# A change to a kernel

A Trainium2 kernel in raw Bass. Each change is traced through the code before it is run; then its result is given, and at the end why.

## The kernel

This version passes the check below. Parts that the changes do not touch are left out, as marked.

~~~python
import math
from contextlib import ExitStack
import concourse.bass as bass
from concourse import mybir
P = 128
ALU = mybir.AluOpType
ACT = mybir.ActivationFunctionType
AX = mybir.AxisListType
F32 = mybir.dt.float32
BF16 = mybir.dt.bfloat16
U8 = mybir.dt.uint8
I32 = mybir.dt.int32
LN_EPS = 1e-5
NORM_EPS = 1e-12
# ... lines 15 to 19 left out
def gnn_stack(nc, x_d, adj_d, Qw, Qb, Kw, Kb, Vw, Vb, a_rel, Pw, Pb, w_k, w_q, W2, a2, out_d):
    N, D = x_d.shape
    NT = N // P
    H = a_rel.shape[2]
    DM = Qw.shape[1]
    DC = DM // P
    REL = 2
    E = w_k.shape[1]
    HALF = 512
    TW = 2 * HALF
    NB = N // TW
    PARTS = 3
    DA = D + 1
    DX = D + 2
    RING = 16
    BLOCKS = N // HALF
    PER_HEAD = BLOCKS * NT
    SLOTS = 6
    TRIO = 3
    MAIN, DEN = 6, 7
    BLKS = 4
    NINE = PARTS * PARTS
    STAGED = 16
    TB = HALF // P
    HB = NT // 2
# ... lines 45 to 48 left out
    with ctx:
        def sb(name, shape, dt=F32):
            return ctx.enter_context(nc.sbuf_tensor(name, shape, dt))
        big = sb("big", [P, NT * N])
        mask = sb("mask", [P, NT, N], U8)
        x = sb("x_nat", [P, NT, D])
        h = sb("h_nat", [P, NT, DX])
        hT = sb("hT", [P, N])
        work = sb("work", [P, NT, D])
# ... lines 58 to 64 stand in the diff
        op_r = sb("op_r", [P, 2, N], BF16)
        wall = sb("wall", [DA, NQ])
        arel = sb("arel", [P, REL, 2 * DC, H])
        pb = sb("pb", [P, D])
        wkq = sb("wkq", [P, 2 * E])
        w2 = sb("w2", [D, D])
        w2T = sb("w2T", [D, D])
        a12 = sb("a12", [D, 2])
        w2c = sb("w2c", [D, DX])
# ... lines 74 to 80 left out
        vrow = part(2 * N).rearrange("p (b n) -> p b n", b=2)
# ... lines 82 to 88 left out
        tab2 = part(3 * NT).rearrange("p (q t) -> p q t", t=NT)
# ... lines 90 to 93 left out
        SW = 32
# ... lines 95 to 97 left out
        accT = outT[:, 0, :]
        blk = outT[:, 1, :].rearrange("p (b n) -> p b n", b=BLKS)
# ... lines 100 to 110 left out
        out2T = outT[:, 0, :]
        vrow2 = outT[:, 2, :]
        half2 = outT[:, 1, :].rearrange("p (c n) -> p c n", c=BLOCKS)
        W2R = 8
        at[0] = H // 2 * N
        w2ring = part(W2R * N).rearrange("p (r n) -> p r n", r=W2R)
# ... lines 117 to 124 left out
        def home(t):
            return t if t < FIRST else FIRST + (t - FIRST) % ROUND
# ... lines 127 to 132 stand in the diff
        qT, kT = op_l[:, 0, :], op_r[:, 0, :]
        y = sb("y_nat", [P, NT, D])
        wflat = work[:, :, :].rearrange("p t d -> p (t d)")
# ... lines 136 to 143 stand in the diff
        v2 = y[:, :, :]
        den_t = y[:, :, :].rearrange("p t d -> p (t d)").rearrange("p (b n) -> p b n", b=2)
# ... lines 146 to 148 left out
        lhs3 = part(N)
        rden = part(N)
        rdis = part(N)
# ... lines 152 to 162 left out
        ps = ctx.enter_context(nc.psum_tensor("ps", [P, 8, HALF], F32))
# ... lines 164 to 168 left out
        names = """x_in w_in a_in l12_in staged0 staged1 vrow_in0 vrow_in1 vrow2 rows_out out_done ids ids2
            ones dve_chain adj_turned adj_copied ln_var ln_std h_ready h_turned hT_ready
# ... lines 171 to 177 stand in the diff
            mirrored sums z_turned th_in th h3_ready h2_ready beta_ready s2_scaled v_ready h_dot coef_ready
            h_scaled g_turned g_read g_read_b""".split()
# ... lines 180 to 184 left out
        def bc(v, n=D):
            return v.unsqueeze(2).to_broadcast([P, NT, n])
        TILES0 = H * PER_HEAD
        BY_ROW = H * BLOCKS - 2
        UNITS = TILES0 // 4 * 3
        LATER = [("adj", n) for n in range(2 * FIRST, 2 * NT)] + [("value", t) for t in range(NT)]
        ORDER = []
# ... lines 192 to 195 left out
        VISITS = -(-len(ORDER) // TRIO)
# ... lines 197 to 279 left out
        for jt in range(1, NT):
# ... lines 281 to 308 left out
        def _(pool):
# ... lines 310 to 327 left out
            pool.wait_ge(s["h_turned"], 1)
# ... lines 329 to 332 left out
            def normalise(n):
                i0 = n % BLOCKS * HALF
                pool.wait_ge(s["main_free"], n + 1)
                pool.wait_ge(rrow_in[n % 2], 16 * (n // 2 + 1))
                dst = accT[:, i0:i0 + HALF] if n < BLOCKS else blk[:, n % BLKS, :]
                pool.tensor_tensor(dst, blk[:, n % BLKS, :], rrow[:, n % 2, :], ALU.mult).then_inc(s["normed"], 1)
# ... lines 339 to 342 left out
            for k in range(TILES0):
# ... lines 344 to 352 left out
                if k % PER_HEAD == 40 and head + 1 < H:
                    if head + 1 == EARLY:
                        pool.wait_ge(s["vals_read"], NT)
# ... lines 356 to 370 stand in the diff
                    pool.wait_ge(s["logs"], 2 * k + 2)
                    pool.tensor_tensor(wB[:, u, :], wB[:, u, :], wA[:, u, :], ALU.subtract).then_inc(s["ratio"], 1)
                if k >= 1:
                    u = (k - 1) % NW
                    pool.wait_ge(s["l2"], k)
                    pool.tensor_tensor(wD[:, u, :], wD[:, u, :], wC[:, u, :], ALU.subtract).then_inc(s["art"], 1)
            hf = h[:, :, 0:D]
            pool.wait_ge(s["beta_ready"], 1)
            pool.tensor_tensor(y[:, :, :], z[:, :, 0:D], bc(stat[:, 0, :]), ALU.mult).then_inc(s["s2_scaled"], 1)
            pool.wait_ge(s["v_ready"], 1)
            pool.tensor_tensor(work[:, :, :], hf, y[:, :, :], ALU.mult).then_inc(s["h_dot"], 1)
            pool.wait_ge(s["coef_ready"], 1)
            pool.tensor_tensor(work[:, :, :], hf, bc(stat[:, 4, :]), ALU.mult).then_inc(s["h_scaled"], 1)
        @block.vector
        def _(dve):
            chain = [0]
            def link(ins):
                chain[0] += 1
                ins.then_inc(s["dve_chain"], 1)
                dve.wait_ge(s["dve_chain"], chain[0])
            def ts(out, in_, s1, s2, o0, o1=None):
                if o1 is None:
                    return dve.tensor_scalar(out, in_, s1, None, o0)
                return dve.tensor_scalar(out, in_, s1, s2, o0, o1)
            def tt(out, a, b, op):
                return dve.tensor_tensor(out, a, b, op)
            roots = [0]
            def root(dst, var, of=slice(0, NT)):
                ts(stat[:, 4, of], var, 1.0, None, ALU.mult).then_inc(s["ln_var"], 1)
# ... lines 400 to 449 left out
            dve.tensor_copy(wall[:, :], ps[0:DA, 7, 0:NQ]).then_inc(s["wall_ready"], 1)
# ... lines 451 to 491 left out
            for dst, src in ((wide_l, slot_l), (wide_r, slot_r)):
                dve.tensor_copy(dst, src.unsqueeze(2).to_broadcast([P, NT, P // SW, SW])).then_inc(s["slots_built"], 1)
# ... lines 494 to 498 left out
            def select(k):
# ... lines 500 to 502 left out
                if k < PER_HEAD and k % NT == 0:
                    dve.wait_ge(s["adj_copied"], 2 * TB * (k // NT + 1))
                dve.copy_predicated(ring[:, k % RING, :], mask[:, jt, i0:i0 + HALF], ps[:, slot("tile", k), :])\
                    .then_inc(s["selected"], 1)
            def reciprocal_row(n):
# ... lines 508 to 510 left out
                dve.reciprocal(rden0[:, b, :], rden0[:, 2 + b, :]).then_inc(s["rden_ready"], 1)
            def add_block(n):
                i0 = n % BLOCKS * HALF
                dve.wait_ge(s["normed"], n + 1)
                if n >= 2 * BLOCKS:
                    dve.wait_ge(s["added"], n - 2 * BLOCKS + 1)
                dve.tensor_tensor(accT[:, i0:i0 + HALF], accT[:, i0:i0 + HALF], blk[:, n % BLKS, :], ALU.add)\
# ... lines 518 to 524 stand in the diff
                    reciprocal_row(k // NT - 1)
                if k % NT == 12 and BLOCKS <= k // NT - 2 < BY_ROW:
                    add_block(k // NT - 2)
                if k == TILES0 // 2:
                    dve.wait_ge(s["l12_in"], 16 * 7)
# ... lines 530 to 575 stand in the diff
                q_part = kq_part[:, c, :].rearrange("p (t e) -> p t e", t=NT)[:, :, E:2 * E]
                dve.tensor_copy(q_slot[:, :, n * E:(n + 1) * E], q_part)
                r = dve.tensor_copy(q_slot[:, :, P // 2 + n * E:P // 2 + (n + 1) * E], q_part)
            r.then_inc(s["q_slots"], 1)
            link(tt(kq_rem, kq, kq, ALU.mult))
            link(dve.reduce_sum(stat[:, 0:2, :].rearrange("p a t -> p (a t)"), kq_rem.rearrange("p (m e) -> p m e", e=E), AX.X))
            dve.reduce_max(small[:, 0:2], stat[:, 0:2, :].rearrange("p a t -> p (a t)").rearrange("p (t w) -> p w t", w=2),
                           AX.X).then_inc(s["mx_done"], 1)
            dve.wait_ge(s["big_ready"], 1)
            link(dve.reduce_max(small[0:1, 2:4], ps[0:1, 6, 0:2 * P].rearrange("p (w n) -> p w n", w=2), AX.X))
            tt(small[0:1, 4:5], small[0:1, 2:3], small[0:1, 3:4], ALU.mult).then_inc(s["big_b"], 1)
            dve.wait_ge(s["kq_t"], 1)
            dve.tensor_copy(qT[0:E2, :].rearrange("p (b n) -> p b n", b=2), psb[0:E2, 0:2, :]).then_inc(s["kq_ready"], 1)
            dve.wait_ge(s["kq_t"], 2)
            dve.tensor_copy(kT[0:E2, 0:TW], psb[0:E2, 2, :]).then_inc(s["kq_ready"], 1)
            dve.wait_ge(s["big_s"], 1)
            ts(small[:, 6:7], ps[:, 6, 2 * P:2 * P + 1], -1.0, None, ALU.mult).then_inc(s["big_bias"], 1)
            for k in range(n1):
# ... lines 594 to 596 left out
                tt(e, e, mask[:, jt, b * TW:(b + 1) * TW], ALU.mult).then_inc(s["e_masked"], 1)
            def take_y(n, c):
                dve.wait_ge(s["y_turned"], n * BLOCKS + c + 1)
                v = ps[:, c, :].rearrange("p (t d) -> p t d", d=P)
                of = slice(c * TB, (c + 1) * TB)
                per_row = stat[:, 3, of]
                link(dve.reduce_sum(work[:, of, :], v.rearrange("p t (w d) -> p t d w", w=2), AX.X))
                if n == 0:
                    link(dve.reciprocal(per_row, work[:, of, D - 1]))
                    link(tt(Y[0][:, of, 1:D], work[:, of, 0:D - 1], per_row.unsqueeze(2).to_broadcast([P, TB, D - 1]),
                            ALU.mult))
                    link(dve.reduce_sum(stat[:, 2, of], Y[0][:, of, 1:D], AX.X))
                    ts(Y[0][:, of, 0:1].rearrange("p t o -> p (t o)"), stat[:, 2, of], -1.0, None, ALU.mult)\
                        .then_inc(s["y_ready"], 1)
# ... lines 611 to 616 stand in the diff
                if n < 2:
                    dve.wait_ge(s["y_ready"], (n + 1) * BLOCKS)
                    link(dve.scalar_tensor_tensor(x[:, :, :], Y[n], (1.0, 0.5)[n], x[:, :, :], ALU.mult, ALU.add))
            for c in range(BLOCKS):
                of = slice(c * TB, (c + 1) * TB)
# ... lines 622 to 628 left out
            dve.reduce_max(small[:, 0:1], s2v[:, 1, :], AX.X).then_inc(s["mx_done"], 1)
            dve.wait_ge(s["mx_read"], 2)
            dve.reduce_max(small[0:1, 20:21], ps[0:1, 4, 3 * P:4 * P], AX.X).then_inc(s["mxrow"], 1)
            dve.wait_ge(s["mxb"], 2)
            link(dve.tensor_copy(small[:, 40:41], ps[:, 4, 3 * P - 1:3 * P]))
            link(ts(s2v[:, 1, :], s2v[:, 1, :], small[:, 40:41], None, ALU.subtract))
            ts(tab2[:, 1, :], s2v[:, 1, :], 1.0 - SLOPE, None, ALU.mult)
            ts(tab2[:, 2, :], s2v[:, 1, :], SLOPE, None, ALU.mult).then_inc(s["tab_in"], 1)
            dve.wait_ge(s["tab_ready"], 2)
# ... lines 638 to 660 stand in the diff
            dve.wait_ge(s["x2"], 2)
            link(dve.scalar_tensor_tensor(x[:, :, :], work[:, :, :], 1.0, x[:, :, :], ALU.subtract, ALU.add))
            layer_norm("h3_ready")
            dve.wait_ge(s["h3_ready"], 1)
            link(tt(work[:, :, :], h[:, :, 0:D], h[:, :, 0:D], ALU.mult))
            link(dve.reduce_sum(h[:, :, DA:DX].rearrange("p t o -> p (t o)"), work[:, :, :], AX.X))
            for v in range(2):
# ... lines 668 to 674 stand in the diff
            top2 = (1.0 - 1e-5) ** 2
            for k in range(n3 + LAG_M):
# ... lines 677 to 685 left out
                if k < n3:
# ... lines 687 to 690 left out
                    ts(wD[:, u, :], ps[:, 0, :], BALL_EPS, top2, ALU.max, ALU.mult).then_inc(s["den_c"], 1)
# ... lines 692 to 764 left out
        def _(act):
# ... lines 766 to 786 left out
            for kind, t in PROLOGUE:
# ... lines 788 to 800 left out
                elif kind == "tab":
# ... lines 802 to 804 left out
                    act.activation(mT[:, :], ps[:, 7, 0:P], ACT.Copy).then_inc(s["m_copied"], 1)
                elif kind == "slots":
# ... lines 807 to 811 left out
                    act.activation(splitT[:, 2 * HALF:], psb[:, 7, HALF:], ACT.Copy).then_inc(s["split_copied"], 1)
            def main_out(n):
                act.wait_ge(s["products"], (n + 1) * NT // 2)
                if n >= BLKS:
# ... lines 816 to 818 left out
                    else:
                        act.wait_ge(s["added"], m - BLOCKS + 1)
                act.activation(blk[:, n % BLKS, :], ps[:, MAIN, :], ACT.Copy).then_inc(s["main_free"], 1)
            def den_out(n):
                act.wait_ge(s["denned"], (n + 1) * NT // 4)
# ... lines 824 to 829 stand in the diff
                    if kind == "tile":
                        act.wait_ge(s["crossed"], k + 1)
                        act.activation(ps[:, at_slot, :], ps[:, at_slot, :], ACT.Relu, scale=-1.0).then_inc(s["relus"], 1)
                    elif kind == "adj":
                        adj_out(k, at_slot)
# ... lines 835 to 851 stand in the diff
            act.wait_ge(s["big_bias"], 1)
            for k in range(n1):
                (jt, b), p2 = TILES1[k], k % 2
                act.wait_ge(s["e_scores"], k + 1)
                act.activation(eT[:, jt, b * TW:(b + 1) * TW], ps[:, 2 * p2:2 * p2 + 2, :].rearrange("p b n -> p (b n)"),
                               ACT.Exp, bias=small[:, 6:7], scale=1.0 / math.sqrt(E)).then_inc(s["e_exp"], 1)
            def y_out(n, c):
# ... lines 859 to 862 left out
                act.activation(yT[:, c * HALF:(c + 1) * HALF], ps[:, 4 + c, :], ACT.Copy).then_inc(s["y_read"], 1)
            def hT_out(c):
                act.wait_ge(s["hc_turned"], c + 1)
                act.activation(hT[0:DA, c * HALF:(c + 1) * HALF], ps[0:DA, c, :], ACT.Copy).then_inc(s["hTc_ready"], 1)
# ... lines 867 to 878 left out
            act.activation(tab2[:, 1:3, :], tab2[:, 1:3, :], ACT.Exp).then_inc(s["tab_ready"], 1)
            for c in range(BLOCKS):
                act.wait_ge(s["row_bc"], c + 1)
                act.activation(ps[:, c, :], ps[:, c, :], ACT.Relu, bias=small[:, 40:41]).then_inc(s["relus"], 1)
# ... lines 883 to 894 stand in the diff
            act.preload_act_table_set("natural_log_exp_and_others")
# ... lines 896 to 902 stand in the diff
            for k in range(n3 + 2):
                if k < n3:
# ... lines 905 to 924 left out
            act.activation(yT[0:DX, TW:N], ps[0:DX, 6:8, :].rearrange("p b n -> p (b n)"), ACT.Copy).then_inc(s["y_read"], 1)
# ... lines 926 to 929 left out
        def _(pe):
# ... lines 931 to 937 left out
            def weights():
                pe.wait_ge(s["w_in"], 16 * 6)
                for n in range(3):
                    cols = wload[:, n, :].rearrange("k (p c) -> k c p", c=DC) if n < 2 else \
# ... lines 942 to 995 left out
            for kind, t in PROLOGUE:
# ... lines 997 to 1018 left out
                elif kind == "split":
# ... lines 1020 to 1022 left out
                    for c in range(nblk):
                        bank, o = (4, c * P) if c < 8 else (7, HALF + (c - 8) * P)
                        r = pe.transpose(psb[:, bank, o:o + P], flat[:, c * P:(c + 1) * P], identb[:, :])
                    r.then_inc(s["split_turned"], 1)
                else:
                    pe.wait_ge(s["adj_copied"], 2 * FIRST)
                    for bank in range(4):
                        pe.wait_ge(s["slots_built"], bank // 2 + 1)
                        for j in range(8):
                            src = (wide_l, wide_r)[bank // 2][:, bank % 2 * 8 + j, :, :].rearrange("p g r -> p (g r)")
# ... lines 1033 to 1063 left out
            def aggregate(u):
                head, n, jt = u // PER_HEAD, u // NT, u % NT
                pe.wait_ge(s["selected"], u + 2)
                if u % PER_HEAD == 0:
                    pe.wait_ge(s["v_scaled"], head + 1)
                if jt == 0 and n >= 1:
                    pe.wait_ge(s["main_free"], n)
# ... lines 1071 to 1074 left out
            def denominators(u):
                head, n, jt = u // PER_HEAD, u // NT, u % NT
                if jt == 0 and n >= 1:
                    pe.wait_ge(s["den_free"], n)
                for w in range(4):
# ... lines 1080 to 1085 stand in the diff
                    if kind == "tile":
                        raise_floor(k)
                for kind, k in trio(v):
                    if kind == "tile":
                        cross(k)
                    elif kind == "adj":
                        turn_adj(k, free_slot("adj", k))
# ... lines 1093 to 1132 stand in the diff
                r = pe.transpose(psb[0:E2, t // 8, t % 8 * P:(t % 8 + 1) * P], q_slot[:, t, :], identb[:, :])
            r.then_inc(s["kq_t"], 1)
# ... lines 1135 to 1137 left out
            r.then_inc(s["big_ready"], 1)
            pe.wait_ge(s["k_slots"], 2 * len(K_PART))
            for t in range(NT // 2):
                r = pe.transpose(psb[0:E2, 2, t * P:(t + 1) * P], k_slot[:, t, :], identb[:, :])
            r.then_inc(s["kq_t"], 1)
            pe.wait_ge(s["big_b"], 2)
            pe.matmul(ps[:, 6, 2 * P:2 * P + 1], onesf[0:1, :], small[0:1, 5:6], start=True, stop=True).then_inc(s["big_s"], 1)
            pe.wait_ge(s["kq_ready"], 2)
            for k in range(n1 + LAG_E):
                if k < n1:
# ... lines 1148 to 1150 left out
                    for w in range(2):
                        r0 = w * P // 2
                        m = pe.matmul(ps[:, 2 * p2 + w, :], qT[r0:r0 + ER, jt * P:(jt + 1) * P],
                                      kT[r0:r0 + ER, b * HALF:(b + 1) * HALF], start=True, stop=True)
                    m.then_inc(s["e_scores"], 1)
# ... lines 1156 to 1161 stand in the diff
                            jt = TILES1[mm - 1 + w // 2][0]
                            m = pe.matmul(ps[SW * w:SW * (w + 1), 4 + c, :], h[:, jt, 1 + SW * (w % 2):1 + SW * (w % 2 + 1)],
# ... lines 1164 to 1187 left out
            pe.wait_ge(s["wall_ready"], 2)
            for n in range(1, APPS):
                for c in range(BLOCKS):
                    pe.wait_ge(s["y_read"], (n - 1) * BLOCKS + c + 1)
                    for jp in range(NT // 2):
                        if c == 0:
                            for b in {1: {0: (0, 1), 2: (2,), 4: (3,)}}.get(n, {2: (3,)}).get(jp, ()):
                                turn_y(n - 1, b)
                            pe.wait_ge(s["y_ready"], (n - 1) * BLOCKS + jp * 2 // TB + 1)
# ... lines 1197 to 1217 left out
            pe.transpose(ps[0:1, 4, 3 * P:4 * P], small[:, 0:1], ident[:, :]).then_inc(s["mx_read"], 1)
            pe.wait_ge(s["mxrow"], 2)
# ... lines 1220 to 1252 stand in the diff
            pe.wait_ge(s["g_read"], 1)
            pe.wait_ge(s["g_read_b"], 1)
            turn(0, lambda t: g3[:, 1, t, :], DX, s["g_turned"])
            pe.wait_ge(s["g_read"], 3)
            pe.wait_ge(s["g_read_b"], 3)
            for k in range(n3 + LAG_S):
                if k < n3:
                    for bank, rhs, sem, read in ((0, rden, s["den"], s["den_c"]), (1, rdis, s["dis"], s["dis_c"])):
# ... lines 1261 to 1265 left out
                        r.then_inc(sem, 1)
# ... lines 1267 to 1310 left out
~~~

## The check

Each version is built for the chip and then run in the instruction-level simulator with its race detector on. The run must end, and the outputs must be finite and agree with the reference within bounds. A version can fail by a data race, a semaphore race, a deadlock, NaN or inf, wrong values, a read of memory that it has not written, or a refusal by the build. The simulator fills memory that was never written with NaN and refuses most reads of bytes that still belong to an earlier tile.

## Change 1, to the kernel above

~~~diff
--- before.py
+++ after.py
@@ -58,7 +58,7 @@
         ident = sb("ident", [P, P])
         identb = sb("identb", [P, P], BF16)
         onesf = sb("onesf", [P, P])
-        fold2 = sb("fold2", [P, D + 1])
+        fold2 = sb("fold2", [P, D + 2])
         stat = sb("stat", [P, 8, NT])
         small = sb("small", [P, 64])
         op_l = sb("op_l", [P, 2, N], BF16)
@@ -127,6 +127,11 @@
         def landed(t):
             return 16 * (1 if t < FIRST else (t - FIRST) // ROUND + 1)
         eT = big[:, :].rearrange("p (t n) -> p t n", t=NT)
+        spare = [vrow[:, n // 2, n % 2 * TW:(n % 2 + 1) * TW] for n in range(4)]
+        sq1, sq2, yr = [spare[n].rearrange("p (t d) -> p t d", t=NT) for n in range(3)]
+        cent = arel[0:D, :, :, :].rearrange("p r c h -> p (r c h)")
+        GROUPS = slice(0, NT - TB), slice(NT - TB, NT)
+        y_mean, y_prod = small[:, 24:24 + NT], small[:, 8:8 + NT]
         Q_PART, K_PART = (0, 0, 0, 1, 1, 2), (0, 1, 2, 0, 1, 0)
         ER = len(Q_PART) * E
         E2 = P // 2 + ER
@@ -136,8 +141,8 @@
         yflat = y[:, :, :].rearrange("p t d -> p (t d)")
         hT2 = hT[:, 0:N // 2]
         KQ = NT * 2 * E
-        kq, kq_rem = wflat[:, 0:KQ], wflat[:, KQ:2 * KQ]
-        kq_part = wflat[:, 2 * KQ:2 * KQ + 3 * KQ // 2].bitcast(BF16).rearrange("p (c n) -> p c n", c=PARTS)
+        kq, kq_rem = spare[3][:, 0:KQ], spare[3][:, KQ:2 * KQ]
+        kq_part = spare[3][:, 2 * KQ:2 * KQ + 3 * KQ // 2].bitcast(BF16).rearrange("p (c n) -> p c n", c=PARTS)
         q_slot = yflat[:, 0:NT * E2 // 2].bitcast(BF16).rearrange("p (t e) -> p t e", t=NT)
         k_slot = hT[:, N // 2:N // 2 + NT * E2 // 4].bitcast(BF16).rearrange("p (t e) -> p t e", t=NT // 2)
         yT = hT
@@ -171,7 +176,7 @@
             w_turned w_copied wa_done wall_ready s_done mx_done mx_read mxrow mxb tab_in tab_ready split_ready
             split_turned split_copied m_turned m_copied m_out vw_done vw_ready vp_done vp_read vals_done vals_read slots_built slots_turned slots_in v_scaled
             based crossed relus floored selected products denned main_free den_free den_dma den_in rden_ready rden_dma rrow_in0 rrow_in1 normed added
-            last_den last_rows acc_rows out_turned fold_ready x_ready q_slots k_slots kq_parts centered squared h_copied kq_ready kqn_done big_ready kq_t big_b big_s
+            last_den last_rows acc_rows out_turned fold_ready x_ready q_slots k_slots kq_parts relu_ready squared means scaled x_back wkq_ready cent_done h_copied kq_ready kqn_done big_ready kq_t big_b big_s
             big_bias e_scores e_exp e_masked e_products y_read y_turned y_ready y_products wh_done
             wh_ready s2_done hc_ready hc_turned hTc_ready row_bc gated products2 denned2 half2_out acc2_out den2_out den2_turned
             x2 den dis den_c dis_c logs ratio un l1 l2 art scl scl_e wgt wm3 turned3
@@ -356,15 +361,19 @@
                     scale_values(head + 1)
                 if k % NT == 14 and 0 <= k // NT - 2 < BY_ROW:
                     normalise(k // NT - 2)
-            pool.wait_ge(s["h_ready"], 2)
-            pool.tensor_copy(h[:, :, 0:D], work[:, :, :]).then_inc(s["h_copied"], 1)
+            pool.wait_ge(s["means"], 1)
+            pool.tensor_tensor(h[:, :, 0:D], yr, bc(y_mean), ALU.subtract).then_inc(s["h_copied"], 1)
             pool.memset(k_slot[:, :, ER:P // 2], 0.0)
+            pool.wait_ge(s["h_copied"], 1)
+            pool.wait_ge(s["scaled"], 1)
+            pool.tensor_tensor(h[:, :, 0:D], h[:, :, 0:D], bc(stat[:, 2, :]), ALU.mult).then_inc(s["h_copied"], 1)
             pool.wait_ge(s["kq_parts"], 1)
             k_part = kq_part.rearrange("p c (b w j e) -> p c w b j e", b=NB, w=2, e=2 * E)
             for w in range(2):
                 for n, c in enumerate(K_PART):
                     pool.tensor_copy(k_slot.rearrange("p (b j) e -> p b j e", b=NB)[:, :, :, w * P // 2 + n * E:w * P // 2 + (n + 1) * E],
                                      k_part[:, c, w, :, :, 0:E]).then_inc(s["k_slots"], 1)
+            pool.tensor_tensor(x[:, :, :], work[:, :, :], bc(stat[:, 7, :]), ALU.add).then_inc(s["x_back"], 1)
             for k in range(n3 + 1):
                 if k < n3:
                     u = k % NW
@@ -518,7 +527,11 @@
                     .then_inc(s["added"], 1)
             dve.wait_ge(s["ids2"], 2)
             link(tt(fold2[:, 0:D], ident[:, 0:D], ident[:, D:2 * D], ALU.add))
-            dve.reduce_sum(fold2[:, D:D + 1], ident[:, 0:P:32], AX.X).then_inc(s["fold_ready"], 1)
+            ts(fold2[:, 0:D], fold2[:, 0:D], -1.0 / D, None, ALU.add)
+            dve.memset(fold2[:, D:DA], 1.0 / D)
+            for w in range(2):
+                ts(cent[:, w * D:(w + 1) * D], ident[0:D, 0:D], -1.0 / D, None, ALU.add)
+            dve.reduce_sum(fold2[:, DA:DX], ident[:, 0:P:32], AX.X).then_inc(s["fold_ready"], 1)
             for k in range(TILES0):
                 select(k)
                 if k % NT == 15 and 0 <= k // NT - 1 < BY_ROW:
@@ -530,46 +543,68 @@
                     dve.wait_ge(s["adj_turned"], 2 * NT)
                     dve.memset(h[:, :, D:DA], 1.0)
                     link(tt(x[:, :, :], x[:, :, :], pb[:, :].unsqueeze(1).to_broadcast([P, NT, D]), ALU.add))
+                    link(dve.reduce_sum(stat[:, 0, :], x[:, :, :], AX.X))
+                    ts(stat[:, 7, :], stat[:, 0, :], 1.0 / D, None, ALU.mult)
+                    link(dve.scalar_tensor_tensor(work[:, :, :], bc(stat[:, 0, :]), -1.0 / D, x[:, :, :], ALU.mult, ALU.add))
+            acc = ps[:, 0:4, 0:TB * DA].rearrange("p b (t d) -> p b t d", d=DA)
+            dve.wait_ge(s["acc_rows"], 1)
+            link(tt(work.rearrange("p (b t) d -> p b t d", t=TB), work.rearrange("p (b t) d -> p b t d", t=TB), acc[:, :, :, 0:D],
+                    ALU.add))
+            mean = stat[:, 7, :].rearrange("p (b t) -> p b t", t=TB)
+            link(tt(mean, mean, acc[:, :, :, D], ALU.add))
+            dve.wait_ge(s["cent_done"], 1)
+            dve.tensor_copy(wkq[:, :], ps[:, 4, D:D + 2 * E]).then_inc(s["wkq_ready"], 1)
             dve.wait_ge(s["w_turned"], 2)
             dve.tensor_copy(w2T[:, :], ps[0:D, 4, 0:D]).then_inc(s["w_copied"], 1)
             dve.tensor_copy(w2c[:, 0:D], w2[:, :])
-            dve.wait_ge(s["last_den"], 1)
-            link(dve.reciprocal(small[:, 48:56], ps[:, 3, 0:8]))
-            dve.wait_ge(s["acc_rows"], 1)
-            link(tt(x[:, :, :], x[:, :, :], ps[:, 0:2, :].rearrange("p b (t d) -> p (b t) d", d=D), ALU.add))
-            dve.wait_ge(s["last_rows"], 1)
-            link(tt(work[:, 8:NT, :], ps[:, 2, :].rearrange("p (t d) -> p t d", d=D),
-                    small[:, 48:56].unsqueeze(2).to_broadcast([P, 8, D]), ALU.mult))
-            link(tt(x[:, 8:NT, :], x[:, 8:NT, :], work[:, 8:NT, :], ALU.add))
-            dve.wait_ge(s["wa_done"], 2)
-            dve.tensor_copy(w2c[:, D:DX], ps[0:D, 4, D:DX]).then_inc(s["wall_ready"], 1)
-            link(dve.reduce_sum(stat[:, 0, :], x[:, :, :], AX.X))
-            dve.scalar_tensor_tensor(work[:, :, :], bc(stat[:, 0, :]), -1.0 / D, x[:, :, :], ALU.mult, ALU.add)\
-                .then_inc(s["centered"], 1)
-            dve.wait_ge(s["centered"], 1)
-            link(ts(y[:, :, :], work[:, :, :], 0.0, None, ALU.max))
-            link(dve.reduce_sum(stat[:, 3, :], y[:, :, :], AX.X))
-            dve.wait_ge(s["squared"], 1)
-            dve.scalar_tensor_tensor(work[:, :, :], bc(stat[:, 3, :]), -1.0 / D, y[:, :, :], ALU.mult, ALU.add)\
-                .then_inc(s["centered"], 1)
-            link(dve.reduce_sum(stat[:, 1, :], h[:, :, 0:D], AX.X))
-            link(ts(stat[:, 1, :], stat[:, 1, :], NORM_EPS ** 2 / D, LN_EPS * NORM_EPS ** 2, ALU.mult, ALU.add))
+            def add_rows(n):
+                bank, t0 = 4 + n, NT - 2 * TB + n * TB
+                rden = small[:, 48 + n * TB:48 + (n + 1) * TB]
+                dve.wait_ge(s["last_den"], n + 1)
+                link(dve.reciprocal(rden, ps[:, 5 + 2 * n, 0:TB]))
+                dve.wait_ge(s["last_rows"], n + 1)
+                for t in range(t0, t0 + TB):
+                    j = t - t0
+                    r = dve.scalar_tensor_tensor(work[:, t, :], ps[:, bank, j * DA:j * DA + D], rden[:, j:j + 1], work[:, t, :],
+                                                 ALU.mult, ALU.add)
+                link(r)
+                of = GROUPS[n]
+                ts(yr[:, of, :], work[:, of, :], 0.0, None, ALU.max).then_inc(s["relu_ready"], 1)
+                rows = ps[:, bank, 0:TB * DA].rearrange("p (t d) -> p t d", d=DA)[:, :, D]
+                link(tt(rden, rden, rows, ALU.mult))
+                link(tt(stat[:, 7, t0:t0 + TB], stat[:, 7, t0:t0 + TB], rden, ALU.add))
+            add_rows(0)
+            of = GROUPS[0]
+            dve.wait_ge(s["relu_ready"], 1)
+            dve.reduce_sum(stat[:, 0, of], yr[:, of, :], AX.X)
             dve.wait_ge(s["squared"], 2)
-            link(dve.reduce_sum(stat[:, 3, :], y[:, :, :], AX.X))
+            dve.reduce_sum(stat[:, 1, of], sq1[:, of, :], AX.X)
+            dve.reduce_sum(stat[:, 3, of], sq2[:, of, :], AX.X)
+            add_rows(1)
+            of = GROUPS[1]
+            dve.wait_ge(s["relu_ready"], 2)
+            link(dve.reduce_sum(stat[:, 0, of], yr[:, of, :], AX.X))
+            ts(y_mean, stat[:, 0, :], 1.0 / D, None, ALU.mult).then_inc(s["means"], 1)
+            dve.wait_ge(s["means"], 1)
+            tt(y_prod, y_mean, stat[:, 0, :], ALU.mult)
+            dve.wait_ge(s["squared"], 4)
+            link(dve.reduce_sum(stat[:, 1, of], sq1[:, of, :], AX.X))
+            ts(stat[:, 1, :], stat[:, 1, :], NORM_EPS ** 2 / D, LN_EPS * NORM_EPS ** 2, ALU.mult, ALU.add)
+            link(dve.reduce_sum(stat[:, 3, of], sq2[:, of, :], AX.X))
+            link(tt(stat[:, 3, :], stat[:, 3, :], y_prod, ALU.subtract))
             link(tt(stat[:, 1, :], stat[:, 1, :], stat[:, 3, :], ALU.max))
             root(stat[:, 2, :], stat[:, 1, :])
-            tt(work[:, :, :], work[:, :, :], bc(stat[:, 2, :]), ALU.mult).then_inc(s["h_ready"], 1)
-            dve.wait_ge(s["h_turned"], 2)
-            dve.tensor_copy(hT2[:, 0:HALF], ps[:, 0, :]).then_inc(s["hT_ready"], 1)
-            dve.wait_ge(s["h_copied"], 1)
+            dve.memset(q_slot[:, :, ER:P // 2], 0.0).then_inc(s["scaled"], 1)
+            dve.wait_ge(s["wa_done"], 2)
+            dve.tensor_copy(w2c[:, D:DX], ps[0:D, 5, 5 * D:5 * D + 2]).then_inc(s["wall_ready"], 1)
             dve.wait_ge(s["kqn_done"], 1)
-            link(dve.tensor_copy(kq.rearrange("p (u w e) -> p w u e", w=2, e=2 * E),
-                                 ps[:, 4:6, 0:KQ // 2].rearrange("p w (u e) -> p w u e", e=2 * E)))
+            link(tt(kq.rearrange("p (u w e) -> p w u e", w=2, e=2 * E),
+                    ps[:, 6:8, 0:KQ // 2].rearrange("p w (u e) -> p w u e", e=2 * E),
+                    stat[:, 2, :].rearrange("p (u w) -> p w u", w=2).unsqueeze(3).to_broadcast([P, 2, NT // 2, 2 * E]), ALU.mult))
             link(dve.tensor_copy(kq_part[:, 0, :], kq))
             link(tt(kq_rem, kq, kq_part[:, 0, :], ALU.subtract))
             link(dve.tensor_copy(kq_part[:, 1, :], kq_rem))
             link(tt(kq_rem, kq_rem, kq_part[:, 1, :], ALU.subtract))
-            dve.memset(q_slot[:, :, ER:P // 2], 0.0)
             dve.tensor_copy(kq_part[:, 2, :], kq_rem).then_inc(s["kq_parts"], 1)
             dve.wait_ge(s["kq_parts"], 1)
             for n, c in enumerate(Q_PART):
@@ -611,6 +646,7 @@
                 else:
                     tt(Y[n][:, of, :], work[:, of, :], per_row.unsqueeze(2).to_broadcast([P, TB, D]), ALU.mult)\
                         .then_inc(s["y_ready"], 1)
+            dve.wait_ge(s["x_back"], 1)
             for n in range(APPS - 1):
                 for c in range(BLOCKS):
                     take_y(n, c)
@@ -638,23 +674,27 @@
             tt(v2.rearrange("p (b t) d -> p b t d", b=BLOCKS), wh[:, :, :, 0:D],
                tab2[:, 2, :].rearrange("p (b t) -> p b t", b=BLOCKS).unsqueeze(3).to_broadcast([P, BLOCKS, TB, D]), ALU.mult)\
                 .then_inc(s["wh_ready"], 1)
-            for jt in range(NT):
-                for b in range(NB):
-                    if jt == 0:
-                        dve.wait_ge(s["vrow2"], 2 * b + 2)
+            def join_halves(c):
+                dve.wait_ge(s["half2_out"], c + 1)
+                dve.tensor_tensor(out2T[0:D, c * HALF:(c + 1) * HALF], ps[0:D, c, :], half2[0:D, c, :], ALU.add)\
+                    .then_inc(s["acc2_out"], 1)
+            for b in range(NB):
+                dve.wait_ge(s["vrow2"], 2 * b + 2)
+                for jt in range(NT):
                     if jt >= W2R:
-                        dve.wait_ge(s["denned2"], (jt - W2R) // 4 * BLOCKS + 2 * b + 2)
+                        dve.wait_ge(s["denned2"], b * NT // 2 + (jt - W2R) // 4 * 2 + 2)
+                    if b == 1 and jt == 6:
+                        join_halves(0)
+                        join_halves(1)
                     dve.scalar_tensor_tensor(w2ring[:, jt % W2R, b * TW:(b + 1) * TW], vrow2[:, b * TW:(b + 1) * TW],
                                              tab2[:, 1, jt:jt + 1], mask[:, jt, b * TW:(b + 1) * TW], ALU.max, ALU.mult)\
                         .then_inc(s["gated"], 1)
-            for c in range(BLOCKS):
-                dve.wait_ge(s["half2_out"], c + 1)
-                dve.tensor_tensor(out2T[0:D, c * HALF:(c + 1) * HALF], ps[0:D, c, :], half2[0:D, c, :], ALU.add)\
-                    .then_inc(s["acc2_out"], 1)
-            dve.wait_ge(s["den2_turned"], 1)
+            join_halves(2)
+            join_halves(3)
+            dve.wait_ge(s["den2_turned"], 2)
             link(dve.reduce_sum(stat[:, 2, :], ps[:, 4:8, :].rearrange("p b (t w r) -> p (b t) w r", w=4, r=32)[:, :, :, 0], AX.X))
             link(dve.reciprocal(stat[:, 3, :], stat[:, 2, :]))
-            dve.wait_ge(s["out_turned"], 1)
+            dve.wait_ge(s["out_turned"], 2)
             link(tt(y[:, :, :], ps[:, 0:2, :].rearrange("p b (t d) -> p (b t) d", d=D), bc(stat[:, 3, :]), ALU.mult))
             ts(work[:, :, :], y[:, :, :], 0.0, None, ALU.min).then_inc(s["x2"], 1)
             link(dve.scalar_tensor_tensor(x[:, :, :], y[:, :, :], 0.0, x[:, :, :], ALU.max, ALU.add))
@@ -668,7 +708,7 @@
                 dve.memset(g3[:, v, :, D + v:D + v + 1], 1.0)
                 r = dve.tensor_copy(g3[:, v, :, D + 1 - v:D + 2 - v], h[:, :, DA:DX])
             r.then_inc(s["h_ready"], 1)
-            for dst, bank, sem, n in ((lhs3, 0, s["h_turned"], 3), (rden, 4, s["g_turned"], 1), (rdis, 0, s["g_turned"], 2)):
+            for dst, bank, sem, n in ((lhs3, 0, s["h_turned"], 4), (rden, 4, s["g_turned"], 1), (rdis, 0, s["g_turned"], 2)):
                 dve.wait_ge(sem, n)
                 dve.tensor_copy(dst[0:DX, 0:TW], ps[0:DX, bank:bank + 2, :].rearrange("p b n -> p (b n)"))\
                     .then_inc(s["g_read"], 1)
@@ -824,6 +864,14 @@
                 if n >= 2:
                     act.wait_ge(s["den_dma"], 16 * (n - 1))
                 act.activation(den_t[:, n % 2, :], ps[:, DEN, :], ACT.Copy).then_inc(s["den_free"], 1)
+            def square(dst, src, n):
+                act.wait_ge(s["relu_ready"], n + 1)
+                act.activation(dst[:, GROUPS[n], :], src[:, GROUPS[n], :], ACT.Square).then_inc(s["squared"], 1)
+            def turned_out(bank, cols, n):
+                act.wait_ge(s["h_turned"], n + 2)
+                o = bank * HALF - n * HALF // 2 + cols.start
+                act.activation(hT2[:, o:o + cols.stop - cols.start], ps[:, bank, cols], ACT.Copy)\
+                    .then_inc(s["hT_ready"], 1)
             for v in range(LAST):
                 for kind, k in trio(v):
                     at_slot = slot(kind, k)
@@ -835,17 +883,20 @@
                     else:
                         values_out(k)
                 for u in range(units(v), units(v + 1)):
-                    if u % 12 == 10:
+                    if u % 12 == (11 if u == UNITS - 1 else 10):
                         main_out(u // 12)
-                    if u % 12 == 11:
+                    if u == UNITS - 2:
                         den_out(u // 12)
-            act.wait_ge(s["centered"], 1)
-            act.activation(h[:, :, 0:D], work[:, :, :], ACT.Square).then_inc(s["squared"], 1)
-            act.wait_ge(s["centered"], 2)
-            act.activation(y[:, :, :], work[:, :, :], ACT.Square).then_inc(s["squared"], 1)
+                        square(sq1, work, 0)
+                    elif u % 12 == 11 and u < UNITS - 1:
+                        den_out(u // 12)
+            square(sq2, yr, 0)
+            turned_out(0, slice(0, HALF), 0)
+            turned_out(1, slice(0, HALF // 2), 0)
+            turned_out(2, slice(0, HALF // 2), 1)
+            square(sq1, work, 1)
+            square(sq2, yr, 1)
             root(2)
-            act.wait_ge(s["h_turned"], 2)
-            act.activation(hT2[:, HALF:2 * HALF], ps[:, 1, :], ACT.Copy).then_inc(s["hT_ready"], 1)
             act.wait_ge(s["big_b"], 1)
             act.activation(small[0:1, 5:6], small[0:1, 4:5], ACT.Sqrt, scale=1.0 / E).then_inc(s["big_b"], 1)
             act.preload_act_table_set("natural_log_exp_and_others")
@@ -883,12 +934,13 @@
                 act.wait_ge(s["relus"], TILES0 + c + 1)
                 act.activation(vrow2[:, c * HALF:(c + 1) * HALF], ps[:, c, :], ACT.Exp, scale=SLOPE - 1.0)\
                     .then_inc(s["vrow2"], 1)
-            for c in range(BLOCKS):
-                act.wait_ge(s["products2"], (NT // 2 - 1) * BLOCKS + c + 1)
-                act.activation(half2[0:D, c, :], ps[D:2 * D, c, :], ACT.Copy).then_inc(s["half2_out"], 1)
-            for c in range(BLOCKS):
-                act.wait_ge(s["denned2"], (NT // 4 - 1) * BLOCKS + c + 1)
-                act.activation(hT[:, c * HALF:(c + 1) * HALF], ps[:, 4 + c, :], ACT.Copy).then_inc(s["den2_out"], 1)
+            for b in range(NB):
+                for c in (2 * b, 2 * b + 1):
+                    act.wait_ge(s["products2"], b * NT + NT - 2 + c % 2 + 1)
+                    act.activation(half2[0:D, c, :], ps[D:2 * D, c, :], ACT.Copy).then_inc(s["half2_out"], 1)
+                for c in (2 * b, 2 * b + 1):
+                    act.wait_ge(s["denned2"], b * NT // 2 + NT // 2 - 2 + c % 2 + 1)
+                    act.activation(hT[:, c * HALF:(c + 1) * HALF], ps[:, 4 + c, :], ACT.Copy).then_inc(s["den2_out"], 1)
             act.wait_ge(s["x2"], 1)
             act.activation(work[:, :, :], work[:, :, :], ACT.Exp).then_inc(s["x2"], 1)
             root(7)
@@ -896,7 +948,7 @@
             act.wait_ge(s["h3_ready"], 1)
             for v in range(2):
                 act.activation(g3[:, v, :, 0:D], h[:, :, 0:D], ACT.Copy, scale=-2.0).then_inc(s["h2_ready"], 1)
-            for dst, bank, sem, n in ((lhs3, 2, s["h_turned"], 3), (rden, 6, s["g_turned"], 1), (rdis, 2, s["g_turned"], 2)):
+            for dst, bank, sem, n in ((lhs3, 2, s["h_turned"], 4), (rden, 6, s["g_turned"], 1), (rdis, 2, s["g_turned"], 2)):
                 act.wait_ge(sem, n)
                 act.activation(dst[0:DX, TW:N], ps[0:DX, bank:bank + 2, :].rearrange("p b n -> p (b n)"), ACT.Copy)\
                     .then_inc(s["g_read_b"], 1)
@@ -1080,6 +1132,37 @@
                     m = pe.matmul(ps[32 * w:32 * (w + 1), DEN, :], q0[:, head, jt + w:jt + w + 1].to_broadcast([P, 32]),
                                   ring[:, (u + w) % RING, :], start=(jt == 0), stop=(jt == NT - 4))
                 m.then_inc(s["denned"], 1)
+            PAIRS = [range(g.start // 2, g.stop // 2) for g in GROUPS]
+            def earlier_heads():
+                pe.wait_ge(s["selected"], TILES0 - 2)
+                pe.wait_ge(s["fold_ready"], 1)
+                pe.wait_ge(s["added"], BY_ROW - BLOCKS)
+                for t in range(NT):
+                    m = pe.matmul(ps[:, t // TB, t % TB * DA:(t % TB + 1) * DA], accT[:, t * P:(t + 1) * P], fold2[:, 0:DA],
+                                  start=True, stop=True)
+                m.then_inc(s["acc_rows"], 1)
+                pe.wait_ge(s["selected"], TILES0 - 1)
+                pe.wait_ge(s["l12_in"], 16 * 7)
+                pe.matmul(ps[:, 4, D:D + 2 * E], cent[:, :], wkq[0:D, :], start=True, stop=True).then_inc(s["cent_done"], 1)
+                pe.transpose(ps[0:D, 4, 0:D], w2[:, :], ident[0:D, 0:D]).then_inc(s["w_turned"], 1)
+            def fold_den(n):
+                pe.wait_ge(s["den_free"], BY_ROW + n + 1)
+                for j in range(TB):
+                    m = pe.matmul(ps[:, 5 + 2 * n, j:j + 1], den_t[:, (BY_ROW + n) % 2, j * P:(j + 1) * P],
+                                  fold2[:, DA:DX], start=True, stop=True)
+                m.then_inc(s["last_den"], 1)
+            def fold_rows(n):
+                pe.wait_ge(s["main_free"], BY_ROW + n + 1)
+                for j in range(TB):
+                    m = pe.matmul(ps[:, 4 + n, j * DA:(j + 1) * DA], blk[:, (BY_ROW + n) % BLKS, j * P:(j + 1) * P],
+                                  fold2[:, 0:DA], start=True, stop=True)
+                m.then_inc(s["last_rows"], 1)
+            def turn_pairs(n):
+                pe.wait_ge(s["relu_ready"], n + 1)
+                for u in PAIRS[n]:
+                    r = pe.transpose(ps[:, u // TB, u % TB * P:(u % TB + 1) * P], yr.rearrange("p t d -> p (t d)")[:, u * P:(u + 1) * P],
+                                     ident[:, :])
+                r.then_inc(s["h_turned"], 1)
             pe.wait_ge(s["vp_read"], BLOCKS)
             for v in range(LAST):
                 for kind, k in trio(v - 1):
@@ -1093,40 +1176,32 @@
                     else:
                         values(k)
                 for u in range(units(v), units(v + 1)):
+                    if u >= UNITS - 3:
+                        u = UNITS - 3 + (u - UNITS + 5) % 3
                     if u % 3 < 2:
                         aggregate(4 * (u // 3) + 2 * (u % 3))
                     else:
                         denominators(4 * (u // 3))
-            pe.wait_ge(s["selected"], TILES0)
-            pe.wait_ge(s["fold_ready"], 1)
-            pe.wait_ge(s["l12_in"], 16 * 7)
-            pe.transpose(ps[0:D, 4, 0:D], w2[:, :], ident[0:D, 0:D]).then_inc(s["w_turned"], 1)
-            pe.wait_ge(s["added"], BY_ROW - BLOCKS)
-            for t in range(NT):
-                m = pe.matmul(ps[:, t // 8, t % 8 * D:(t % 8 + 1) * D], accT[:, t * P:(t + 1) * P], fold2[:, 0:D],
-                              start=True, stop=True)
-            m.then_inc(s["acc_rows"], 1)
-            pe.wait_ge(s["den_free"], BY_ROW + 2)
-            for c in range(8):
-                m = pe.matmul(ps[:, 3, c:c + 1], den_t[:, c // 4, c % 4 * P:(c % 4 + 1) * P], fold2[:, D:D + 1],
-                              start=True, stop=True)
-            m.then_inc(s["last_den"], 1)
-            pe.wait_ge(s["main_free"], BY_ROW + 2)
-            for c in range(8):
-                m = pe.matmul(ps[:, 2, c * D:(c + 1) * D], blk[:, (BY_ROW + c // 4) % BLKS, c % 4 * P:(c % 4 + 1) * P],
-                              fold2[:, 0:D], start=True, stop=True)
-            m.then_inc(s["last_rows"], 1)
-            pe.wait_ge(s["w_copied"], 4)
-            pe.matmul(ps[0:D, 4, D:DX], w2T[:, :], a12[:, :], start=True, stop=True).then_inc(s["wa_done"], 1)
-            pe.wait_ge(s["h_ready"], 2)
-            for u in range(NT // 2):
-                r = pe.transpose(ps[:, u // TB, u % TB * P:(u % TB + 1) * P], wflat[:, u * P:(u + 1) * P], ident[:, :])
-            r.then_inc(s["h_turned"], 1)
-            pe.wait_ge(s["hT_ready"], 4)
-            for u in range(NT // 2):
-                for w in range(2):
-                    m = pe.matmul(ps[:, 4 + w, u * 2 * E:(u + 1) * 2 * E], hT2[w * D:(w + 1) * D, u * P:(u + 1) * P],
-                                  wkq[w * D:(w + 1) * D, :], start=True, stop=True)
+                if v == VISITS:
+                    earlier_heads()
+                elif v == VISITS + 1:
+                    pe.wait_ge(s["selected"], TILES0)
+                    fold_den(0)
+                    pe.wait_ge(s["w_copied"], 4)
+                    pe.wait_ge(s["wkq_ready"], 1)
+                    fold_rows(0)
+            turn_pairs(0)
+            fold_den(1)
+            pe.matmul(ps[0:D, 5, 5 * D:5 * D + 2], w2T[:, :], a12[:, :], start=True, stop=True).then_inc(s["wa_done"], 1)
+            fold_rows(1)
+            turn_pairs(1)
+            pe.wait_ge(s["wkq_ready"], 1)
+            for n in range(2):
+                pe.wait_ge(s["hT_ready"], 4 + n)
+                for u in PAIRS[n]:
+                    for w in range(2):
+                        m = pe.matmul(ps[:, 6 + w, u * 2 * E:(u + 1) * 2 * E], hT2[w * D:(w + 1) * D, u * P:(u + 1) * P],
+                                      wkq[w * D:(w + 1) * D, :], start=True, stop=True)
             m.then_inc(s["kqn_done"], 1)
             pe.wait_ge(s["q_slots"], 1)
             for t in range(NT):
@@ -1156,6 +1231,8 @@
                 mm = k - LAG_E
                 if mm >= 1 and mm % 2:
                     pe.wait_ge(s["e_masked"], mm + 1)
+                    if mm == 1:
+                        pe.wait_ge(s["h_copied"], 2)
                     b = TILES1[mm][1]
                     for c in (2 * b, 2 * b + 1):
                         for w in range(4):
@@ -1220,33 +1297,38 @@
             pe.matmul(ps[:, 4, 3 * P - 1:3 * P], onesf[0:1, :], small[0:1, 20:21], start=True, stop=True).then_inc(s["mxb"], 1)
             row_scores(2)
             row_scores(3)
+            def turn_out(b):
+                pe.wait_ge(s["den2_out"], 2 * b + 2)
+                for t in range(b * HB, (b + 1) * HB):
+                    r = pe.transpose(ps[:, 4 + t // 4, t % 4 * P:(t % 4 + 1) * P], hT[:, t * P:(t + 1) * P], ident[:, :])
+                r.then_inc(s["den2_turned"], 1)
+                pe.wait_ge(s["acc2_out"], 2 * b + 2)
+                for t in range(b * HB, (b + 1) * HB):
+                    r = pe.transpose(ps[:, t // 8, t % 8 * D:(t % 8 + 1) * D], out2T[0:D, t * P:(t + 1) * P], ident[0:D, 0:D])
+                r.then_inc(s["out_turned"], 1)
             pe.wait_ge(s["wh_ready"], 1)
-            for jp in range(NT // 2):
-                for c in range(BLOCKS):
-                    pe.wait_ge(s["gated"], 4 * jp + 2 + c // 2 + 1)
-                    for w in range(4):
-                        jt = 2 * jp + w // 2
-                        m = pe.matmul(ps[SW * w:SW * (w + 1), c, :], v2[:, jt, SW * (w % 2):SW * (w % 2 + 1)],
-                                      w2ring[:, jt % W2R, c * HALF:(c + 1) * HALF],
-                                      start=(jp == 0), stop=(jp == NT // 2 - 1))
-                    m.then_inc(s["products2"], 1)
-                if jp % 2:
-                    for c in range(BLOCKS):
+            for b in range(NB):
+                for jp in range(NT // 2):
+                    pe.wait_ge(s["gated"], b * NT + 2 * jp + 2)
+                    for c in (2 * b, 2 * b + 1):
                         for w in range(4):
-                            jt = 2 * jp - 2 + w
-                            m = pe.matmul(ps[32 * w:32 * (w + 1), 4 + c, :], tab2[:, 2, jt:jt + 1].to_broadcast([P, 32]),
+                            jt = 2 * jp + w // 2
+                            m = pe.matmul(ps[SW * w:SW * (w + 1), c, :], v2[:, jt, SW * (w % 2):SW * (w % 2 + 1)],
                                           w2ring[:, jt % W2R, c * HALF:(c + 1) * HALF],
-                                          start=(jp == 1), stop=(jp == NT // 2 - 1))
-                        m.then_inc(s["denned2"], 1)
-            pe.wait_ge(s["den2_out"], BLOCKS)
-            for t in range(NT):
-                r = pe.transpose(ps[:, 4 + t // 4, t % 4 * P:(t % 4 + 1) * P], hT[:, t * P:(t + 1) * P], ident[:, :])
-            r.then_inc(s["den2_turned"], 1)
-            pe.wait_ge(s["acc2_out"], BLOCKS)
-            for t in range(NT):
-                r = pe.transpose(ps[:, t // 8, t % 8 * D:(t % 8 + 1) * D], out2T[0:D, t * P:(t + 1) * P], ident[0:D, 0:D])
-            r.then_inc(s["out_turned"], 1)
-            pe.wait_ge(s["h_ready"], 3)
+                                          start=(jp == 0), stop=(jp == NT // 2 - 1))
+                        m.then_inc(s["products2"], 1)
+                    if jp % 2:
+                        for c in (2 * b, 2 * b + 1):
+                            for w in range(4):
+                                jt = 2 * jp - 2 + w
+                                m = pe.matmul(ps[32 * w:32 * (w + 1), 4 + c, :], tab2[:, 2, jt:jt + 1].to_broadcast([P, 32]),
+                                              w2ring[:, jt % W2R, c * HALF:(c + 1) * HALF],
+                                              start=(jp == 1), stop=(jp == NT // 2 - 1))
+                            m.then_inc(s["denned2"], 1)
+                    if b == 1 and jp == 4:
+                        turn_out(0)
+            turn_out(1)
+            pe.wait_ge(s["h_ready"], 2)
             pe.wait_ge(s["h2_ready"], 2)
             turn(0, lambda t: h[:, t, :], DX, s["h_turned"])
             turn(4, lambda t: g3[:, 0, t, :], DX, s["g_turned"])
~~~

### Trace

1. The hunks in order.
 - Setup: `fold2` widens to D+2. `spare`, `sq1`, `sq2`, `yr` and `kq*` alias `vrow`, `cent` aliases `arel`, and semaphores are added.
 - Pool: builds h from `yr` and `y_mean`, scales it, and restores x (`x_back`).
 - Vector: builds centred `fold2` and `cent`, then accumulates rows by group (banks 0-5 and 7), sums squares and forms kq from banks 6-7.
 - Scalar: `square`, `turned_out` (banks 0, 1, 2), and the last `main_out`/`den_out` are swapped.
 - Tensor: `earlier_heads`, `fold_den`, `fold_rows`, `turn_pairs`, and the last three units rotate.
 - Second layer: loops go b outermost, with `join_halves` and `turn_out`. `h_turned` is now 4 and `h_ready` 2 at the end.

2. Sizes. D=64 fits `ident[:, D:2 * D]`, so DA=65 and DX=66. HALF=512 and TB=4. NT is taken as 16, from the two TW blocks in a row. E is at most 10, since E2 = 64+6E must fit 128 partitions. With E=8, KQ=256, and `spare[3]` needs 512+384=896 of 1024 words, which fits. `cent` must be 128 wide to be the stationary operand of the matmul into all 128 partitions of `ps[:, 4, D:D + 2 * E]`. That width comes from DC*H, whose values are not printed, so it is left open.

3. Does the fold algebra hold? `fold2[:, 0:D]` becomes the two-half identity minus 1/D, so a product with `accT` gives the folded row minus its mean. Column D holds 1/D and gives the mean. `work` starts as x minus its mean and `stat[:, 7]` as the mean, and both are added to consistently. The in-place `ts` follows a `link`, and the later reader waits `fold_ready`.

4. Rotation of the last units on the tensor queue. For u=UNITS-3 the index is UNITS-3+(2%3)=UNITS-1, the denominators. The next two give UNITS-3 and UNITS-2, the aggregates. `denominators` now runs before `aggregate` waits for `selected`. The line `pe.wait_ge(s["selected"], TILES0)` at v==VISITS+1 covers it if the last units fall in the visit after. `units` is left out. The scalar side matches: `den_out` for the last block is at UNITS-2 and `main_out` at UNITS-1.

5. Could the scalar `square(sq1, work, 0)` block the last `main_out`? It needs `relu_ready` 1 from `add_rows(0)`, which needs `last_den` 1 and `last_rows` 1. Those need `den_free` and `main_free` at BY_ROW+1, which belong to the block before the last. They also need `w_copied` 4 and `wkq_ready`, which the vector engine gives before `add_rows(0)`. No cycle appears.

6. Bank 4. `cent_done` is raised by the matmul into `ps[:, 4, D:D + 2 * E]`, and the next tensor instruction transposes w2 into `ps[0:D, 4, 0:D]`. The vector copy of columns 64 and up waits only `cent_done`. The bytes are disjoint but the bank is shared and no wait orders the two. The Trainium skill (PSUM page) calls two engines on one bank and quadrant at one time a collision. In time, the vector engine first runs two linked adds over the acc rows after `acc_rows`, while the tensor queue needs only two short instructions. An overlap in time is unlikely.

7. Banks 5 and 7. `fold_den(0)` writes bank 5 after all selects. The `wa_done` matmul into bank 5 follows `turn_pairs(0)`, which waits `relu_ready` 1, past the reciprocal of bank 5. `fold_den(1)` uses bank 7 after `den_free` reaches BY_ROW+2. kqn products into 6-7 come after `relu_ready` 2, past the read of bank 7.

8. Transposes of `yr`, by hand. `GROUPS` is slice(0,12), slice(12,16), so `PAIRS` is range(0,6), range(6,8). `turn_pairs` writes `ps[:, u // TB, u % TB * P:...]`.
 - u=0..3: bank 0, columns 0:512.
 - u=4,5: bank 1, columns 0:256.
 - u=6: 6//4=1 and 6%4=2, so bank 1, columns 256:384.
 - u=7: bank 1, columns 384:512.

9. Where does the scalar engine read them?
 - `turned_out(0, slice(0, HALF), 0)`: bank 0, to hT2 0:512. It matches.
 - `turned_out(1, slice(0, HALF // 2), 0)`: bank 1 0:256, to 512:768. It matches.
 - `turned_out(2, slice(0, HALF // 2), 1)`: waits `h_turned` 3, reads bank 2 columns 0:256, o = 1024-256+0 = 768, to hT2 768:1024.
 The destination is that of pairs 6 and 7, but the source is bank 2, where `turn_pairs` never writes.

10. What is in bank 2 then? `earlier_heads` wrote `ps[:, t // TB, ...]` for t=8..11 there, 4*65=260 columns. Nothing printed in between writes bank 2: `fold_rows` uses 4 and 5, `fold_den` 5 and 7. So columns 0:256 are written, finite, stale accumulator rows, untransposed. No NaN and no unwritten read arises. Bank 1 columns 256:512 are never copied.

11. Consequence. `hT2[.., u*P:..]` for u=6,7 is the stationary side of the kqn products, so k and q of row tiles 12-15 are built from unrelated data. They are scaled by `stat[:, 2, :]`, split and used for every exp score of a quarter of the rows and columns. The softmax, Y, x and the later layers take it in.

12. A neighbour effect: the write of pairs 6-7 into bank 1 is not ordered behind the scalar read of bank 1 0:256, for `turn_pairs(1)` waits only `relu_ready` 2. Bytes are disjoint. In time, the vector engine waits `squared` 2, then does two 768-element sums and `add_rows(1)`, over 2 us. The two scalar copies take about 1 us after the same square. An actual overlap is unlikely.

13. Counts of `hT_ready`: two earlier, then 3, 4, 5. Waits 4 and 5 match groups 0 and 1. `h_turned` goes 1, 2, 3, then 4.

14. Aliases against the exp writes to eT: pool reads `yr` before `h_copied` 1 and later raises `k_slots`, which gates kq and the first scores. `x_back` precedes `take_y` writing `work`. The aggregate reading h waits `h_copied` 2 at mm==1.

15. Second layer. `denned2` rises 8 per b, and jt=8 of b=1 waits 8+0+2=10, the pairs covering jt 0-3. `products2` for b=0, c=0 waits 15, and for c=1 it waits 16. `join_halves(0)` and `(1)` come at jt 6 of b=1, and `turn_out(0)` at jp 4 waits `acc2_out` 2, so no cycle. Its transposes use bank 0 after it was joined and banks 4-5 after `den2_out` 2.

16. Weighing. The bank 2 read is certain on every schedule and gives finite, wrong k and q for a quarter of the nodes. The shared-bank accesses of banks 4 and 1 are possible races only, disjoint in bytes and apart in time. The forecast is wrong values, with a bank conflict report as the next candidate.

Verdict before the run: it gives wrong values (chance of passing: 5 in 100).

### Result

The version failed with a data race.

~~~text
PsumBankConflict: PSUM bank conflict (core 0): DVE READ(ps) and the earlier PE WRITE(ps) both use PSUM bank 4, partitions 0-31, and nothing orders them: the earlier instruction is PE instruction #2961 and engine DVE is only synchronized with PE instructions through #2960.
Prior Instruction I-10743 :  PE Matmult out=[dt.float32@ps_set+2048:[[4096, 64], [1, 64]]] in=[dt.float32@ident_set:[[128, 64], [1, 64]], dt.float32@w2_set:[[64, 64], [1, 64]]] start_tensor_calc=True stop_tensor_calc=True is_transpose=True tile_size=(64, 64) tile_position=(0, 0)  update:S[w_turned]++1
Current Instruction I-3267 : DVE TensorCopy wait:S[cent_done]>=1 out=[dt.float32@wkq_set:[[16, 128], [1, 16]]] in=[dt.float32@ps_set+2112:[[4096, 128], [1, 16]]]  update:S[wkq_ready]++1
~~~

## Trying a fix

Step 6 found it: DVE's `wkq` copy waits only `cent_done` (PE #2960), while PE #2961, the `w2` transpose that raises `w_turned`, writes bank 4. The copy must wait `w_turned` 2. Step 9's slip, pairs 6 and 7 in bank 1 instead of bank 2, also needs mending.

~~~diff
--- before.py
+++ after.py
@@ -554,6 +554,6 @@
             link(tt(mean, mean, acc[:, :, :, D], ALU.add))
             dve.wait_ge(s["cent_done"], 1)
+            dve.wait_ge(s["w_turned"], 2)
             dve.tensor_copy(wkq[:, :], ps[:, 4, D:D + 2 * E]).then_inc(s["wkq_ready"], 1)
-            dve.wait_ge(s["w_turned"], 2)
             dve.tensor_copy(w2T[:, :], ps[0:D, 4, 0:D]).then_inc(s["w_copied"], 1)
             dve.tensor_copy(w2c[:, 0:D], w2[:, :])
@@ -1161,5 +1161,6 @@
                 pe.wait_ge(s["relu_ready"], n + 1)
                 for u in PAIRS[n]:
-                    r = pe.transpose(ps[:, u // TB, u % TB * P:(u % TB + 1) * P], yr.rearrange("p t d -> p (t d)")[:, u * P:(u + 1) * P],
+                    o = u + n * TB // 2
+                    r = pe.transpose(ps[:, o // TB, o % TB * P:(o % TB + 1) * P], yr.rearrange("p t d -> p (t d)")[:, u * P:(u + 1) * P],
                                      ident[:, :])
                 r.then_inc(s["h_turned"], 1)
~~~

Both bank 4 reads now follow the transpose, and `fold_rows(0)` still waits for both copies. Neither preceding tensor instruction waits for this copy, so no cycle arises. For n=1, o is 8 and 9, so pairs 6 and 7 fill bank 2 columns 0:256, which `turned_out` reads, and bank 1 stays free of later writes. Bank 2's accumulator rows were read before `relu_ready`. The remaining risk is a later conflict or one in the left-out visits. Chance of passing: 87 in 100.

The patched version failed with a data race.

~~~text
RaceCondition: Single-core race (core 0)
WRITE(big) without proper synchronization with prior op WRITE(big) which is Activation instruction #637, but this WRITE is only synchronized with Activation instructions through #636.
Prior Instruction I-5690 : ACT Activation wait:S[added]>=24 out=[dt.float32@big_set+3584:[[32768, 128], [1, 512]]] in=[dt.float32@ps_set+3072:[[4096, 128], [1, 512]], 0, 1, 0] func=ActivationFunctionType.Copy  update:S[main_free]++1
Current Instruction I-5698 : ACT Activation wait:S[added]>=24 out=[dt.float32@big_set+3584:[[32768, 128], [1, 512]]] in=[dt.float32@ps_set+3072:[[4096, 128], [1, 512]], 0, 1, 0] func=ActivationFunctionType.Copy  update:S[main_free]++1
~~~

### A second try, on top of the first

The run stops at a fault printed in change 1 but missed by the first patch; the bank 4 message is gone. Both instructions named are Activation copies of bank 6 (`ps_set+3072`) into one slot at `big_set+3584`, both waiting `added` 24. `main_out` writes that form into `blk`, and the equal wait and slot suggest the same n. `UNITS` is a multiple of 12, so UNITS-1 leaves remainder 11 and UNITS-2 leaves 10. The changed condition picks 11 only for UNITS-1: at UNITS-2 it still compares with 10 and calls `main_out(u // 12)`, and at UNITS-1 it calls the same block again, with no wait between the writes. The repair must drop the call at UNITS-2, since `den_out` and `square` belong there and the rotated tensor units finish the products last.

~~~diff
--- before.py
+++ after.py
@@ -884,5 +884,5 @@
                         values_out(k)
                 for u in range(units(v), units(v + 1)):
-                    if u % 12 == (11 if u == UNITS - 1 else 10):
+                    if u % 12 == (11 if u >= UNITS - 2 else 10):
                         main_out(u // 12)
                     if u == UNITS - 2:
~~~

At UNITS-2 the remainder 10 no longer matches, so only `den_out` and `square` run there, and `main_out` runs once, at UNITS-1. `main_free` then ends at BY_ROW+2, the count `fold_rows(1)` waits for. The square now precedes the last `main_out`; it needs only `fold_rows(0)`, which waits for the block before, so no cycle shows. A further fault in the left-out visit order or in the later layers remains possible. Chance of passing: 84 in 100.

The patched version passed the check.

The run confirms that the message of each try is gone and that, with pairs 6 and 7 in bank 2, the outputs agree; the patched version was not run on a chip. It cures all three faults. It gives up the `wkq` copy's overlap with the `w2` transpose. No run tested the bank 2 hunk alone.

The first forecast's "bank 1 stays free of later writes" is false: the later transposes of `q_slot` write banks 0 and 1. The second's "it needs only `fold_rows(0)`" is false: `relu_ready` 1 also needs `fold_den(0)` and the work before it. Its "with no wait between the writes" is false too: `square` waits `relu_ready` 1 between them, but neither that wait nor those printed in `main_out` count the first copy.

## Why change 1 failed

The deciding rule is the checker's: two engines in one PSUM bank and partitions need an order, even at disjoint columns. In the starting kernel the first read of bank 4 stood behind `w_turned` 2 and the second behind `wa_done` 2, whose matmul itself waited `w_copied` 4.

The second fault has its own rule: two ScalarE writes of the same bytes need a wait or an explicit drain to order them in the check, although one engine issues both. The starting kernel called `main_out` once per block, at remainder 10.

A chip can be harmed by the first fault. The Trainium skill (PSUM page) makes a TensorE write and a VectorE read at one time in one bank and quadrant a `PSUM_COLLISION` with wrong reads, even at disjoint columns. Whether they overlap in time was not run.

The trace in hindsight. Step 6 found the exact pair and wrote that "no wait orders the two", then set it aside with "An overlap in time is unlikely". The check has its race detector on, and it asks for an order, not for distance in time. Step 12 made the same mistake for bank 1, and step 16 ranked both too low.

Step 4 is wrong in "The scalar side matches": it did not put UNITS-2 through the condition. The run after the first patch showed the double call as a race. The first call already brings `main_free` to BY_ROW+2, so `fold_rows(1)` can read the `blk` slot while the second call rewrites it. Nothing printed writes bank 6 between the two calls, so both copy the same values, and the printed lines show no wrong value from this fault on a chip.

Steps 8 to 11 hold: pairs 6 and 7 went to bank 1 while bank 2 was read. Wrong values were likely, but no run showed them, because the races stopped the first two runs and the first patch had already mended the bank. The patched version writes these pairs to bank 2, which also removes the unordered write of step 12.

To carry over. When a change adds a PSUM read behind one matmul's semaphore, look at every later tensor instruction into the same bank and quadrant. If the reader's waits do not cover one and nothing orders it after the reader, count a conflict, whatever the columns or likely timing. When a change makes the last iteration a special case, put each of the last indices through every changed condition.
